# Stage A of the two-layer convolution kernel: blur evacuation moved to ScalarE, residual add moved to GpSimd, pipeline lags and the VectorE slot rearranged

A Trainium2 kernel in raw Bass, reviewed for correctness before it was run.

## The reference

~~~python
import numpy as np
import jax
import jax.numpy as jnp
def _softmax(x, axis=-1):
    return jax.nn.softmax(x, axis=axis)
def _gelu(x):
    return jax.nn.gelu(x, approximate=True)
def _silu(x):
    return jax.nn.silu(x)
def _sigmoid(x):
    return jax.nn.sigmoid(x)
def _layernorm(x, axis=-1, eps=1e-5):
    m = jnp.mean(x, axis=axis, keepdims=True)
    v = jnp.var(x, axis=axis, keepdims=True)
    return (x - m) / jnp.sqrt(v + eps)
def _scatter_add(tgt, idx, src, axis=0):
    return tgt.at[idx].add(src)
def _segment_sum(src, seg, n):
    return jax.ops.segment_sum(src, seg, n)
kernel_name = 'mk_conv_preact_d2_conv_nchw512_3983f2'
def setup_inputs(seed: int = 0):
    np.random.seed(seed)
    _w = jnp.asarray
    def _rec_inputs():
        import jax
        import jax.numpy as jnp
        _gk = jax.random.key(seed)
        x = 0.0002103 + 1 * jax.random.normal(jax.random.fold_in(_gk, 1), (16, 512, 64, 64), jnp.float32)
        return x
    x = _rec_inputs()
    def _L0_conv_setup():
        import jax, jax.numpy as jnp
        import numpy as np
        PAD0, PAD1 = (2, 1)
        def make_kernel(k1d):
            k = jnp.asarray(k1d, dtype=jnp.float32)
            k = k[None, :] * k[:, None]
            return k / k.sum()
        key = jax.random.key(seed)
        x = jax.random.normal(key, (16, 512, 64, 64), dtype=jnp.float32)
        kernel = make_kernel([1.0, 3.0, 3.0, 1.0])
        return {'x': x, 'kernel': kernel}
    _L0_conv_all = _L0_conv_setup()
    _L0_conv_in = {k: v for k, v in _L0_conv_all.items() if k in ('kernel', )}
    del _L0_conv_all
    def _L1_conv_setup():
        import jax, jax.numpy as jnp
        import numpy as np
        import math
        PERMS = ((0, 1, 2, 3, 4, 5, 6, 7), (3, 0, 1, 2, 5, 6, 7, 4), (2, 3, 0, 1, 6, 7, 4, 5), (1, 2, 3, 0, 7, 4, 5, 6), (4, 5, 6, 7, 0, 1, 2, 3), (5, 6, 7, 4, 3, 0, 1, 2), (6, 7, 4, 5, 2, 3, 0, 1), (7, 4, 5, 6, 1, 2, 3, 0))
        def d4_1x1(x, w):
            b, C, h, ww = x.shape
            cout, cin, _ = w.shape
            W = jnp.stack([w[..., jnp.array(p)] for p in PERMS], axis=1)
            xr = x.reshape(b, cin, 8, h, ww)
            y = jnp.einsum('ogif,bifhw->boghw', W, xr)
            return y.reshape(b, cout * 8, h, ww)
        def group_norm(x, gamma, beta, num_groups, eps=1e-05):
            b, C, h, w = x.shape
            xg = x.reshape(b, num_groups, C // num_groups, h, w)
            mean = xg.mean(axis=(2, 3, 4), keepdims=True)
            var = xg.var(axis=(2, 3, 4), keepdims=True)
            xn = ((xg - mean) / jnp.sqrt(var + eps)).reshape(b, C, h, w)
            return xn * gamma[None, :, None, None] + beta[None, :, None, None]
        def unfold_patches(x, k):
            b, C, h, w = x.shape
            p = (k - 1) // 2
            xp = jnp.pad(x, ((0, 0), (0, 0), (p, p), (p, p)))
            pats = jnp.stack([xp[:, :, i:i + h, j:j + w] for i in range(k) for j in range(k)], axis=2)
            return pats
        key = jax.random.key(seed)
        ks = jax.random.split(key, 4)
        b, H, W = (8, 56, 56)
        cin, cout, rr, k, gc = (64, 64, 2, 3, 16)
        cmid = cin // rr
        G = cout // gc
        x = jax.random.normal(ks[0], (b, cin * 8, H, W), jnp.float32)
        w_v = jax.random.normal(ks[1], (cout, cin, 8), jnp.float32) / math.sqrt(8 * cin / 2)
        w1 = jax.random.normal(ks[2], (cmid, cin, 8), jnp.float32) / math.sqrt(8 * cin / 2)
        gn_gamma = jnp.ones((cmid * 8,), jnp.float32)
        gn_beta = jnp.zeros((cmid * 8,), jnp.float32)
        w2 = jax.random.normal(ks[3], (k * k * G, cmid), jnp.float32) / math.sqrt(cmid)
        b2 = jnp.zeros((k * k * G,), jnp.float32)
        return {'x': x, 'w_v': w_v, 'w1': w1, 'gn_gamma': gn_gamma, 'gn_beta': gn_beta, 'w2': w2, 'b2': b2}
    _L1_conv_all = _L1_conv_setup()
    _L1_conv_in = {k: v for k, v in _L1_conv_all.items() if k in ('w_v', 'w1', 'gn_gamma', 'gn_beta', 'w2', 'b2', )}
    del _L1_conv_all
    return {
        "x": x,
        "L0_conv_kernel": _L0_conv_in["kernel"],
        "L1_conv_w_v": _L1_conv_in["w_v"],
        "L1_conv_w1": _L1_conv_in["w1"],
        "L1_conv_gn_gamma": _L1_conv_in["gn_gamma"],
        "L1_conv_gn_beta": _L1_conv_in["gn_beta"],
        "L1_conv_w2": _L1_conv_in["w2"],
        "L1_conv_b2": _L1_conv_in["b2"],
    }
def reference(x, L0_conv_kernel, L1_conv_w_v, L1_conv_w1, L1_conv_gn_gamma, L1_conv_gn_beta, L1_conv_w2, L1_conv_b2):
    import jax
    import jax.numpy as jnp
    def _L0_conv_ref(x, kernel):
        import jax, jax.numpy as jnp
        import numpy as np
        PAD0, PAD1 = (2, 1)
        def make_kernel(k1d):
            k = jnp.asarray(k1d, dtype=jnp.float32)
            k = k[None, :] * k[:, None]
            return k / k.sum()
        N, C, H, W = x.shape
        kh, kw = kernel.shape
        w = jnp.flip(kernel, (0, 1))[None, None]
        xr = x.reshape(N * C, 1, H, W)
        out = jax.lax.conv_general_dilated(xr, w, window_strides=(1, 1), padding=((PAD0, PAD1), (PAD0, PAD1)), dimension_numbers=('NCHW', 'OIHW', 'NCHW'))
        Ho = H + PAD0 + PAD1 - kh + 1
        Wo = W + PAD0 + PAD1 - kw + 1
        return out.reshape(N, C, Ho, Wo)
    def _L1_conv_ref(x, w_v, w1, gn_gamma, gn_beta, w2, b2):
        import jax, jax.numpy as jnp
        import numpy as np
        import math
        PERMS = ((0, 1, 2, 3, 4, 5, 6, 7), (3, 0, 1, 2, 5, 6, 7, 4), (2, 3, 0, 1, 6, 7, 4, 5), (1, 2, 3, 0, 7, 4, 5, 6), (4, 5, 6, 7, 0, 1, 2, 3), (5, 6, 7, 4, 3, 0, 1, 2), (6, 7, 4, 5, 2, 3, 0, 1), (7, 4, 5, 6, 1, 2, 3, 0))
        def d4_1x1(x, w):
            b, C, h, ww = x.shape
            cout, cin, _ = w.shape
            W = jnp.stack([w[..., jnp.array(p)] for p in PERMS], axis=1)
            xr = x.reshape(b, cin, 8, h, ww)
            y = jnp.einsum('ogif,bifhw->boghw', W, xr)
            return y.reshape(b, cout * 8, h, ww)
        def group_norm(x, gamma, beta, num_groups, eps=1e-05):
            b, C, h, w = x.shape
            xg = x.reshape(b, num_groups, C // num_groups, h, w)
            mean = xg.mean(axis=(2, 3, 4), keepdims=True)
            var = xg.var(axis=(2, 3, 4), keepdims=True)
            xn = ((xg - mean) / jnp.sqrt(var + eps)).reshape(b, C, h, w)
            return xn * gamma[None, :, None, None] + beta[None, :, None, None]
        def unfold_patches(x, k):
            b, C, h, w = x.shape
            p = (k - 1) // 2
            xp = jnp.pad(x, ((0, 0), (0, 0), (p, p), (p, p)))
            pats = jnp.stack([xp[:, :, i:i + h, j:j + w] for i in range(k) for j in range(k)], axis=2)
            return pats
        k, gc = (3, 16)
        b, _, h, w = x.shape
        cmid = w1.shape[0]
        G = w2.shape[0] // (k * k)
        t = jax.nn.relu(group_norm(d4_1x1(x, w1), gn_gamma, gn_beta, cmid))
        tr = t.reshape(b, cmid, 8, h, w)
        wgt = jnp.einsum('oi,bighw->boghw', w2, tr) + b2[None, :, None, None, None]
        wv = wgt.reshape(b, G, k, k, 8, h, w)
        s = [wv[:, :, :, :, g] for g in range(8)]
        sw = [jnp.swapaxes(s[g], 2, 3) for g in range(4, 8)]
        trans = [s[0], jnp.rot90(s[1], 1, (2, 3)), jnp.rot90(s[2], 2, (2, 3)), jnp.rot90(s[3], 3, (2, 3)), jnp.rot90(sw[0], 3, (2, 3)), jnp.rot90(sw[1], 2, (2, 3)), jnp.rot90(sw[2], 1, (2, 3)), sw[3]]
        wv = jnp.stack(trans, axis=4)
        wv = wv.reshape(b, G, k * k, 8, h, w)[:, :, None]
        wv = jnp.swapaxes(wv, 3, 4)
        xv = d4_1x1(x, w_v)
        pats = unfold_patches(xv, k).reshape(b, G, gc, 8, k * k, h, w)
        out = (wv * pats).sum(axis=4)
        return out.reshape(b, G * gc * 8, h, w)
    def _gn(v, G=32, eps=1e-5):
        B_, C_, H_, W_ = v.shape
        g = v.reshape(B_, G, C_ // G, H_, W_)
        m = jnp.mean(g, axis=(2, 3, 4), keepdims=True)
        s = jnp.var(g, axis=(2, 3, 4), keepdims=True)
        return ((g - m) / jnp.sqrt(s + eps)).reshape(v.shape)
    def _ln_c(v, eps=1e-6):
        m = jnp.mean(v, axis=1, keepdims=True)
        s = jnp.var(v, axis=1, keepdims=True)
        return (v - m) / jnp.sqrt(s + eps)
    def _ln_t(v, eps=1e-5):
        m = jnp.mean(v, axis=-1, keepdims=True)
        s = jnp.var(v, axis=-1, keepdims=True)
        return (v - m) / jnp.sqrt(s + eps)
    def _to_tokens(v):
        B_, C_, H_, W_ = v.shape
        return v.reshape(B_, C_, H_ * W_).transpose(0, 2, 1)
    def _from_tokens(t, like):
        B_, C_, H_, W_ = like.shape
        return t.transpose(0, 2, 1).reshape(B_, C_, H_, W_)
    x = x + _L0_conv_ref(_gn(x), L0_conv_kernel)
    x = x + _L1_conv_ref(_gn(x), L1_conv_w_v, L1_conv_w1, L1_conv_gn_gamma, L1_conv_gn_beta, L1_conv_w2, L1_conv_b2)
    return x
_drawn_inputs = setup_inputs
def setup_inputs(seed=0):
    import zlib
    import numpy as np
    out = dict(_drawn_inputs(seed))
    spreads = {'L1_conv_gn_gamma': (1.0, 0.2), 'L1_conv_gn_beta': (0.0, 0.1), 'L1_conv_b2': (0.0, 0.1)}
    factors = {}
    for name, (base, spread) in spreads.items():
        noise = np.random.default_rng([zlib.crc32(name.encode()), seed]).standard_normal(out[name].shape)
        drawn = base * np.exp(spread * noise) if base else spread * noise
        out[name] = jnp.asarray(drawn.astype(out[name].dtype))
    for name, factor in factors.items():
        out[name] = (out[name] * factor).astype(out[name].dtype)
    return out
~~~

## The kernel before

This version passed the check below.

Parts that the change does not touch are left out, as marked.

~~~python
from contextlib import ExitStack
import concourse.bass as bass
from concourse import mybir
F32, F16, I32 = mybir.dt.float32, mybir.dt.float16, mybir.dt.int32
ALU = mybir.AluOpType
ACT = mybir.ActivationFunctionType
AX_X = mybir.AxisListType.X
P = 128
B, C, H, W = 16, 512, 64, 64
HW = H * W
CG, CM, GR = 4, 16, 8
EPS = 1e-5
STEPS = CM // 2
GPS = CG
PAIRS = 2 * CG * GR // 2
TAPS0 = 4
XP = 68
X_RING, OUT_RING = 8, 4
SETUP_A = 3
N_RING = 4
BUILT = TAPS0
BANDS = 4
UNITS, UR = 4, 4
UPX = UR * W
KT = C // P
CMID = 32 * GR
MT = CMID // P
TAPS1 = 9
QM = 4
GRANS = CM // QM
VP = W + 2
BR = H // BANDS + 2
ROWS = [6, 4, 4, 4]
AHEAD = GRANS - 1
P_TAPS, D_TAPS = (0, 2, 4, 5, 7, 8), (1, 3, 6)
NP = len(P_TAPS)
ADD_AT = (4, 7)
FINISH_AT = 3
WV_BANKS = 5
ACC_RING = 4
LOAD_AT = {1: 0, 5: 1, 9: 2}
LOAD_LAST_AT = 15
NORMALIZE_AT = {2: 0, 6: 1, 10: 2}
ABOVE_AT = 9
RSTD_AT = (14, 4)
WHOLE = 2
SETUP = 4
# ... lines 48 to 50 left out
def program(nc, x, shifts, mean_a, kern, member_of, w1t, wvt, w2t, w2mask, b2t, gamma, beta, mean_b, out, x1):
    with ExitStack() as top:
        def sem(name, ctx=top):
            return ctx.enter_context(nc.semaphore(name))
        ps = top.enter_context(nc.psum_tensor("ps", [P, 8, 512], F32))
        x1_scale = top.enter_context(nc.sbuf_tensor("x1_scale", [P, B * KT], F32))
        x1_bias = top.enter_context(nc.sbuf_tensor("x1_bias", [P, B * KT], F32))
        with ExitStack() as ctx:
            stage_a(nc, ctx, sem, ps, x, shifts, mean_a, kern, member_of, x1, x1_scale, x1_bias)
        with ExitStack() as ctx:
            stage_b(nc, ctx, sem, ps, x1, w1t, wvt, w2t, w2mask, b2t, gamma, beta, mean_b, out, x1_scale, x1_bias)
def stage_a(nc, ctx, sem, ps, x, shifts, mean_a, kern, member_of, x1, x1_scale, x1_bias):
    def sb(name, shape, dtype=F32):
        return ctx.enter_context(nc.sbuf_tensor(name, shape, dtype))
    NS = B * STEPS
    x_in = sb("x_in", [P, X_RING, PAIRS * W])
    x_out = sb("x_out", [P, OUT_RING, PAIRS * W])
    xn = sb("xn", [P, N_RING, PAIRS * XP])
    shift_m = sb("shift_m", [P, TAPS0, P])
    band = sb("band", [P, TAPS0, P])
    kern_b = sb("kern_b", [P, TAPS0 * TAPS0])
    ones = sb("ones", [P, P])
    member = sb("member", [P, 2 * CG])
    power = sb("power", [P, GPS])
    table_s = sb("table_s", [P, B, STEPS * GPS])
    table_b = sb("table_b", [P, B, STEPS * GPS])
    pick = sb("pick", [P, B * KT, 2 * CG])
    six = sb("six", [P, 2 * GPS, 6])
    mv = sb("mv", [P, 2 * GPS, 2])
    dev = sb("dev", [P, 2 * GPS])
    spread = sb("spread", [P, 2 * GPS])
    var_eps = sb("var_eps", [P, 2 * GPS])
    norm_s = sb("norm_s", [P, 2, GPS])
    norm_b = sb("norm_b", [P, 2, GPS])
    const_in = sem("a_const_in")
    sp_apart, dve_apart = sem("a_sp_apart"), sem("a_dve_apart")
    setup = sem("a_setup")
    built = sem("built")
    x_loaded = [sem(f"x_loaded{r}") for r in range(X_RING)]
    x1_stored = [sem(f"x1_stored{r}") for r in range(OUT_RING)]
    x_added = sem("x_added")
    xn_ready = sem("xn_ready")
    blurred = sem("blurred")
    norm_ready = sem("norm_ready")
    local_done = sem("local_done")
    mean_done = sem("mean_done")
    spread_done = sem("spread_done")
    var_done = sem("var_done")
    var_eps_done = sem("var_eps_done")
    rstd_done = sem("rstd_done")
    rstd1_done = sem("rstd1_done")
    stats_chain = sem("stats_chain")
    table_done = sem("table_done")
    picked = sem("picked")
    MEAN_BANK, VAR_BANK = 4, 5
    BLUR_LAG, X1_LAG = 3, 4
    FIRST = BLUR_LAG + OUT_RING
    LAST = STEPS + X1_LAG + 1
    def has(i, k, lag=0):
        return not isinstance(i, int) or 0 <= i * STEPS + k - lag < NS
    def group(buf, pitch, width, lo, g):
        return buf.rearrange("p (m c h w) -> p m c h w", m=2, c=CG, w=pitch)[:, :, g, :, lo:lo + width]
    def where(i, k):
        return i + k // STEPS, k % STEPS
    def columns(i, k):
        return slice(0 if has(i, k) else GPS, 2 * GPS if has(i, k, X1_LAG) else GPS)
    def pipeline(engine, slot):
        for k in range(FIRST):
            slot(0, k)
        with engine.Fori(0, B - 1) as i:
            for k in range(FIRST, FIRST + STEPS):
                slot(i, k)
        for k in range(FIRST, LAST + 1):
            slot(B - 1, k)
    block = ctx.enter_context(nc.Block())
    @block.sync
    def _(sp):
        def load(i, k):
            img, s = where(i, k)
            sp.dma_start(x_in[:, k % X_RING, :], x[img, s]).then_inc(x_loaded[k % X_RING], 16)
        def store(i, k):
            img, s = where(i, k)
            src = x_out[:, k % OUT_RING, :].rearrange("p (m a w) -> p m a w", m=2, w=W)
            for m in range(2):
                dst = x1[img, (2 * s + m) * 32:(2 * s + m + 1) * 32].rearrange("(a t) h w -> (t h) a w", t=2)
                sp.dma_start(dst, src[:, m]).then_inc(x1_stored[k % OUT_RING], 16)
        def slot(i, k, more=True):
            wait_apart(sp, sp_apart, x_added, i * (STEPS * GPS) + GPS * (k + 1))
            store(i, k)
            if more:
                load(i, k + X_RING)
        load(0, 0)
        for dst, src in ((ones, mean_a), (kern_b, kern.partition_broadcast(P)), (shift_m, shifts),
                         (member, member_of)):
            sp.dma_start(dst[:], src).then_inc(const_in, 16)
        for k in range(1, X_RING):
            load(0, k)
        with sp.Fori(0, B - 1) as i:
            for k in range(STEPS):
                slot(i, k)
        for k in range(STEPS):
            slot(B - 1, k, more=False)
        for r in range(OUT_RING):
            sp.wait_ge(x1_stored[r], 32 * (NS // OUT_RING))
    @block.scalar
    def _(act):
        def normalize(i, k):
            r = k % N_RING
            act.wait_ge(norm_ready, i * STEPS + k + 1)
            if has(i, k, N_RING):
                act.wait_ge(blurred, i * (STEPS * GPS) + GPS * (k - N_RING + 1))
            for g in range(GPS):
                src = group(x_in[:, k % X_RING, :], W, W, 0, g)
                nc.scalar.activation(group(xn[:, r, :], XP, W, 2, g), src, ACT.Identity,
                                     bias=norm_b[:, k % 2, g:g + 1],
                                     scale=norm_s[:, k % 2, g:g + 1]).then_inc(xn_ready, 1)
        act.wait_ge(setup, SETUP_A)
        for k in range(N_RING):
            normalize(0, k)
        with act.Fori(0, B - 1) as i:
            for k in range(N_RING, N_RING + STEPS):
                normalize(i, k)
        for k in range(N_RING, STEPS):
            normalize(B - 1, k)
    @block.tensor
    def _(pe):
        def mean_over_partitions(i, k):
            c = columns(i, k)
            pe.wait_ge(local_done, i * STEPS + k + 1)
            nc.tensor.matmul(ps[:, MEAN_BANK, c], ones[:], mv[:, c, 0], start=True, stop=True)\
                .then_inc(mean_done, 1)
        def var_over_partitions(i, k):
            c = columns(i, k)
            pe.wait_ge(spread_done, i * STEPS + k + 1)
            nc.tensor.matmul(ps[:, VAR_BANK, c], ones[:], spread[:, c], start=True, stop=True)\
                .then_inc(var_done, 1)
        def blur(i, k, g):
            n = i * (STEPS * GPS) + GPS * k + g
            pe.wait_ge(xn_ready, n + 1)
            if has(i, k, 1):
                pe.wait_ge(x_added, n - GPS + 1)
            for v in range(TAPS0):
                mm = nc.tensor.matmul(ps[:, g, :], band[:, v, :], group(xn[:, k % N_RING, :], XP, W, v, g),
                                      start=(v == 0), stop=(v == TAPS0 - 1))
            mm.then_inc(blurred, 1)
        def slot(i, k):
            blurs = has(i, k, BLUR_LAG)
            if blurs:
                blur(i, k - BLUR_LAG, 0)
            if k >= 1 and (has(i, k, 1) or has(i, k, X1_LAG + 1)):
                var_over_partitions(i, k - 1)
            if blurs:
                blur(i, k - BLUR_LAG, 1)
                blur(i, k - BLUR_LAG, 2)
                blur(i, k - BLUR_LAG, 3)
            if has(i, k) or has(i, k, X1_LAG):
                mean_over_partitions(i, k)
        pe.wait_ge(const_in, 64)
        pe.wait_ge(built, BUILT)
        pipeline(pe, slot)
    @block.gpsimd
    def _(pool):
        nc.gpsimd.memset(power[:], -0.5).then_inc(setup, 1)
        rows = xn[:].rearrange("p r (a w) -> p (r a) w", w=XP)
        nc.gpsimd.memset(rows[:, :, 0:2], 0.0).then_inc(setup, 1)
        nc.gpsimd.memset(rows[:, :, 2 + W:], 0.0).then_inc(setup, 1)
        pool.wait_ge(setup, SETUP_A)
        def slot(i, k):
            if has(i, k, 1) or has(i, k, X1_LAG + 1):
                pool.wait_ge(var_eps_done, i * STEPS + k)
            if has(i, k, 1):
                if has(i, k, 3):
                    pool.wait_ge(xn_ready, i * (STEPS * GPS) + GPS * (k - 2))
                nc.gpsimd.tensor_tensor(norm_s[:, (k - 1) % 2, :], var_eps[:, 0:GPS], power[:], ALU.pow)\
                    .then_inc(rstd_done, 1)
            if has(i, k, X1_LAG + 1):
                img, s = where(i, k - X1_LAG - 1)
                nc.gpsimd.tensor_tensor(table_s[:, img, s * GPS:(s + 1) * GPS], var_eps[:, GPS:], power[:], ALU.pow)\
                    .then_inc(rstd1_done, 1)
        pipeline(pool, slot)
    @block.vector
    def _(dve):
        CHAIN = 3
        def chain_at(i, k, n):
            return i * (STEPS * CHAIN) + CHAIN * k + n
        def local_stats(buf, j):
            for g in range(GPS):
                last = nc.vector.bn_stats(six[:, j * GPS + g, :],
                                          buf.rearrange("p (m c w) -> p m c w", m=2, c=CG)[:, :, g, :])
            return last
        def aggregate(i, k):
            c = columns(i, k)
            wait_apart(dve, dve_apart, stats_chain, chain_at(i, k, 1))
            for g in range(c.start, c.stop):
                last = nc.vector.bn_aggr(mv[:, g, :], six[:, g, :])
            last.then_inc(local_done, 1)
        def spreads(i, k):
            c = columns(i, k)
            dve.wait_ge(local_done, i * STEPS + k + 1)
            dve.wait_ge(mean_done, i * STEPS + k + 1)
            nc.vector.tensor_tensor(dev[:, c], mv[:, c, 0], ps[:, MEAN_BANK, c], ALU.subtract)\
                .then_inc(stats_chain, 1)
            dve.wait_ge(stats_chain, chain_at(i, k, 2))
            nc.vector.tensor_tensor(dev[:, c], dev[:, c], dev[:, c], ALU.mult).then_inc(stats_chain, 1)
            dve.wait_ge(stats_chain, chain_at(i, k, 3))
            nc.vector.tensor_tensor(spread[:, c], dev[:, c], mv[:, c, 1], ALU.add).then_inc(spread_done, 1)
        def add_eps(i, k):
            c = columns(i, k)
            dve.wait_ge(var_done, i * STEPS + k + 1)
            nc.vector.tensor_scalar(var_eps[:, c], ps[:, VAR_BANK, c], EPS, None, ALU.add)\
                .then_inc(var_eps_done, 1)
        def offset(mean, rstd, dst, done):
            nc.vector.scalar_tensor_tensor(out=dst, in0=mean, scalar=-1.0, in1=rstd,
                                           op0=ALU.mult, op1=ALU.mult).then_inc(done, 1)
        def offsets(i, k):
            if has(i, k):
                dve.wait_ge(rstd_done, i * STEPS + k + 1)
                offset(ps[:, MEAN_BANK, 0:GPS], norm_s[:, k % 2, :], norm_b[:, k % 2, :], norm_ready)
            if has(i, k, X1_LAG):
                img, s = where(i, k - X1_LAG)
                dve.wait_ge(rstd1_done, i * STEPS + k - X1_LAG + 1)
                offset(ps[:, MEAN_BANK, GPS:2 * GPS], table_s[:, img, s * GPS:(s + 1) * GPS],
                       table_b[:, img, s * GPS:(s + 1) * GPS], table_done)
        def add_x(i, k, g):
            r = k % OUT_RING
            dve.wait_ge(blurred, i * (STEPS * GPS) + GPS * k + g + 1)
            if g == 0 and has(i, k, OUT_RING):
                dve.wait_ge(x1_stored[r], i * (32 * STEPS // OUT_RING) + 32 * (k // OUT_RING))
            nc.vector.tensor_tensor(group(x_out[:, r, :], W, W, 0, g).rearrange("p m h w -> p m (h w)"),
                                    ps[:, g, :].rearrange("p (m n) -> p m n", m=2),
                                    group(x_in[:, k % X_RING, :], W, W, 0, g).rearrange("p m h w -> p m (h w)"),
                                    ALU.add).then_inc(x_added, 1)
        def slot(i, k):
            now, now1 = has(i, k), has(i, k, X1_LAG)
            before = k >= 1 and (has(i, k, 1) or has(i, k, X1_LAG + 1))
            adds = has(i, k, BLUR_LAG)
            last = None
            if before:
                spreads(i, k - 1)
            if now:
                dve.wait_ge(x_loaded[k % X_RING], i * (16 * STEPS // X_RING) + 16 * (k // X_RING + 1))
                last = local_stats(x_in[:, k % X_RING, :], 0)
            if adds:
                add_x(i, k - BLUR_LAG, 0)
            if before:
                add_eps(i, k - 1)
            if now1:
                dve.wait_ge(x_added, i * (STEPS * GPS) + GPS * (k - X1_LAG + 1))
                last = local_stats(x_out[:, (k - X1_LAG) % OUT_RING, :], 1)
            if last is not None:
                last.then_inc(stats_chain, 1)
            if adds:
                add_x(i, k - BLUR_LAG, 1)
            if before:
                offsets(i, k - 1)
            if now or now1:
                aggregate(i, k)
            if adds:
                add_x(i, k - BLUR_LAG, 2)
                add_x(i, k - BLUR_LAG, 3)
        dve.wait_ge(const_in, 64)
        n = 0
        for u in range(TAPS0):
            for v in range(TAPS0):
                j = (TAPS0 - 1 - u) * TAPS0 + TAPS0 - 1 - v
                if u == 0:
                    last = nc.vector.tensor_scalar(band[:, v, :], shift_m[:, u, :], kern_b[:, j:j + 1], None, ALU.mult)
                else:
                    last = nc.vector.scalar_tensor_tensor(out=band[:, v, :], in0=shift_m[:, u, :],
                                                          scalar=kern_b[:, j:j + 1], in1=band[:, v, :],
                                                          op0=ALU.mult, op1=ALU.add)
            last.then_inc(built, 1)
            n += 1
            dve.wait_ge(built, n)
        pipeline(dve, slot)
        dve.wait_ge(table_done, NS)
        n = 0
        for table, dst in ((table_s, x1_scale), (table_b, x1_bias)):
            nc.vector.scalar_tensor_tensor(out=pick[:], in0=table[:].rearrange("p b (t e) -> p (b t) e", e=2 * CG),
                                           scalar=1.0, in1=member[:].unsqueeze(1).to_broadcast([P, B * KT, 2 * CG]),
                                           op0=ALU.mult, op1=ALU.mult)\
                .then_inc(picked, 1)
            n += 1
            dve.wait_ge(picked, n)
            nc.vector.tensor_reduce(dst[:], pick[:], AX_X, ALU.add).then_inc(picked, 1)
            n += 1
            dve.wait_ge(picked, n)
def stage_b(nc, ctx, sem, ps, x1, w1t, wvt, w2t, w2mask, b2t, gamma, beta, mean_b, out, x1_scale, x1_bias):
    def sb(name, shape, dtype=F32):
        return ctx.enter_context(nc.sbuf_tensor(name, shape, dtype))
    xm = sb("xm", [P, KT, BANDS * BR * W])
    xs = sb("xs", [P, KT, BANDS * UPX])
    t = sb("t", [P, MT, UNITS, BANDS * UPX])
    t_last = sb("t_last", [P, MT, BANDS * UPX])
    val = sb("val", [P, CM, UR + 2, VP])
    acc = sb("acc", [P, ACC_RING, QM * UPX])
    acc_d = sb("acc_d", [P, 2, QM * UPX])
    prod_p = sb("prod_p", [P, 2, QM * UPX])
    prod_d = sb("prod_d", [P, QM * UPX])
# ... lines 350 to 366 left out
    w1_in, const_in = sem("w1_in"), sem("b_const_in")
    sp_apart, act_apart, dve_apart = (sem(f"b_{e}_apart") for e in ("sp", "act", "dve"))
    setup = sem("b_setup")
    w2_built = sem("w2_built")
# ... lines 371 to 391 left out
    N_GRAN = UNITS * GRANS
    banks = [range(TAPS1)[2 * b:2 * b + 2] for b in range(WV_BANKS)]
    V_BANKS = [QM if n < GRANS else QM // 2 for n in range(N_GRAN)]
    OWN = 5
    LEAD_MM = 4 * UNITS + sum(V_BANKS[:AHEAD])
    PERIOD_MM = 4 * UNITS + sum(V_BANKS)
    CONV_AT = {1: (3, 0), 2: (0, 0), 4: (0, 1), 5: (3, 1), 6: (1, 0), 8: (1, 1), 10: (2, 0), 11: (2, 1)}
    def taps_of(tap):
        return ps[:, tap // 2, tap % 2 * UPX:(tap % 2 + 1) * UPX]
    def period_base(i):
        return i * PERIOD_MM + LEAD_MM
# ... lines 403 to 407 left out
    def t_end(i, u):
        if isinstance(i, int) and i == 0:
            return 4 * (u + 1)
        last = max(step for step, (unit, _) in CONV_AT.items() if unit == u)
# ... lines 412 to 420 left out
    def first(i, k=0):
        return isinstance(i, int) and i == 0 and k <= 0
    def xm_rows(kt, u):
        return xm[:, kt, :].rearrange("p (q n) -> p q n", q=BANDS)[:, :, W + u * UPX:W + (u + 1) * UPX]
# ... lines 425 to 428 left out
    def _(sp):
        def load_xm(i, u):
# ... lines 431 to 435 left out
            for kt in range(KT):
                src = x1[i, kt * P:(kt + 1) * P].rearrange("c (q r) w -> c q (r w)", q=BANDS)[
                    :, :, u * UPX:(u + 1) * UPX]
                sp.dma_start(xs_rows(kt) if u == UNITS - 1 else xm_rows(kt, u), src).then_inc(xm_loaded[u], 16)
        def load_resid(i, n):
            u, q4, r = (n // GRANS) % UNITS, n % GRANS, n % ACC_RING
# ... lines 442 to 444 left out
            for q in range(BANDS):
                src = x1[img].rearrange("(m e) h w -> e m (h w)", m=CM)[
                    :, q4 * QM:(q4 + 1) * QM, (q * 16 + u * UR) * W:(q * 16 + (u + 1) * UR) * W]
                dst = acc[32 * q:32 * q + 32, r, :].rearrange("p (m n) -> p m n", m=QM)
                sp.dma_start(dst, src).then_inc(resid_in[r], 16)
        def store(i, n):
            wait_apart(sp, sp_apart, summed, i * N_GRAN + n + 1)
# ... lines 452 to 455 left out
        load_xm(0, 1)
        for dst, src in ((w2, w2t), (wv, wvt), (blk, mean_b), (b2, b2t), (gam, gamma), (bet, beta)):
            sp.dma_start(dst[:], src).then_inc(const_in, 16)
        sp.dma_start(mask, w2mask).then_inc(const_in, 16)
        load_xm(0, 2)
# ... lines 461 to 464 left out
        def period(i, more=True, ahead=True, begin=False):
            for n in range(N_GRAN):
                if more and n in LOAD_AT:
                    load_xm(i + 1, LOAD_AT[n])
                if ahead and n == LOAD_LAST_AT:
                    load_xm(i + 2, UNITS - 1)
                if more or n + 2 < N_GRAN:
                    load_resid(i, n + 2)
                if not (begin and n == 0):
                    store(i, n - 1)
        period(0, begin=True)
        with sp.Fori(1, B - 2) as i:
            period(i)
        period(B - 2, ahead=False)
# ... lines 479 to 482 left out
    @block.tensor
    def _(pe):
        class Ring:
            base, n = 0, 0
        def take():
            if not (isinstance(Ring.base, int) and Ring.base == 0 and Ring.n < 2):
                pe.wait_ge(kept, Ring.base + Ring.n - 1)
            b = RING0 + Ring.n % 2
            Ring.n += 1
            return b
        def conv_t(i, u, halves):
            if u == UNITS - 1:
                pe.wait_ge(xs_ready, KT * (i + 1))
            else:
                pe.wait_ge(xm_ready, i * (KT * (UNITS - 1)) + KT * (u + 1))
            for m in halves:
                for h in range(2):
                    b = take()
                    for kt in range(KT):
                        rows = xs_rows(kt) if u == UNITS - 1 else xm_rows(kt, u)
                        mm = nc.tensor.matmul(ps[:, b, :], w1[:, kt, m * P:(m + 1) * P],
                                              rows[:, 2 * h:2 * h + 2, :], start=(kt == 0), stop=(kt == KT - 1))
                    mm.then_inc(mm_full, 1)
        def values(n, halves=(0, 1)):
            u, m0 = n // GRANS, n % GRANS * QM
            per = QM // V_BANKS[n]
            for m in range(m0 + halves[0] * QM // 2, m0 + (halves[-1] + 1) * QM // 2, per):
                b = take()
                for x in range(per):
                    row, at = (0 if u == 0 else u * UR + 2), x * ROWS[u] * W
                    for kt in range(KT):
                        for q in range(BANDS):
                            r0 = (q * BR + row) * W
                            mm = nc.tensor.matmul(ps[32 * q:32 * q + 32, b, at:at + ROWS[u] * W],
                                                  wv[:, kt, (m + x) * 32:(m + x + 1) * 32],
                                                  xm[:, kt, r0:r0 + ROWS[u] * W],
                                                  start=(kt == 0), stop=(kt == KT - 1), skip_group_check=True)
                mm.then_inc(mm_full, 1)
        def tap_weights(i, u):
            pe.wait_ge(t_ready, i * (MT * UNITS) + MT * (u + 1))
            for b in range(WV_BANKS):
                if not first(i, u):
                    pe.wait_ge(*product_done(i, GRANS * u - 1, banks[b][-1]))
                for tap in banks[b]:
                    for kt in range(MT):
# ... lines 528 to 534 left out
        def means(i):
            pe.wait_ge(t_local, i + 1)
            nc.tensor.matmul(ps[:, STAT_BANK, 0:MT], blk[:], mv[:, :, 0], start=True, stop=True).then_inc(t_mean, 1)
        def variances(i):
            pe.wait_ge(t_spread, i + 1)
            nc.tensor.matmul(ps[:, STAT_BANK, 8:8 + MT], blk[:], spread[:], start=True, stop=True)                .then_inc(t_var, 1)
        def lead(i):
            pe.wait_ge(xm_above, i + 1)
            values(0)
            means(i)
# ... lines 545 to 549 left out
            values(2, [1])
        pe.wait_ge(w1_in, 16)
        for u in range(UNITS):
            conv_t(0, u, range(MT))
        pe.wait_ge(const_in, 16 * 7)
        pe.wait_ge(setup, SETUP)
        pe.wait_ge(w2_built, 1)
        pe.wait_ge(xm_above, 1)
        values(0)
        means(0)
# ... lines 560 to 563 left out
        def period(i, more=True):
            Ring.base, Ring.n = i * PERIOD_MM, LEAD_MM
            for n in range(N_GRAN):
                if n % GRANS == GRANS - 1 and n < N_GRAN - 1:
                    tap_weights(i, n // GRANS + 1)
                if n + AHEAD == 2 * GRANS:
                    pe.wait_ge(xm_whole, WHOLE * (i + 1))
                if n + AHEAD < N_GRAN:
                    values(n + AHEAD)
                if more and n in CONV_AT:
                    u, half = CONV_AT[n]
                    conv_t(i + 1, u, [half])
            if more:
                lead(i + 1)
        period(0)
        with pe.Fori(1, B - 1) as i:
            period(i)
        period(B - 1, more=False)
    @block.scalar
    def _(act):
        class Ring:
            base, n = 0, 0
        def take():
            act.wait_ge(mm_full, Ring.base + Ring.n + 1)
            b = RING0 + Ring.n % 2
            Ring.n += 1
            return b
        def normalize(i, u):
            wait_apart(act, act_apart, xm_loaded[u], (i + 1) * (16 * KT))
            for kt in range(KT):
                v, done = (xs_rows(kt), xs_ready) if u == UNITS - 1 else (xm_rows(kt, u), xm_ready)
                nc.scalar.activation(v, v, ACT.Identity, bias=x1_bias[:, bass.ds(i * KT + kt, 1)],
                                     scale=x1_scale[:, bass.ds(i * KT + kt, 1)]).then_inc(done, 1)
        bands = xm[:].rearrange("p k (q n) -> p k q n", q=BANDS)
        last_rows = xs[:].rearrange("p k (q n) -> p k q n", q=BANDS)
        def rows_above(i):
            if not first(i):
                act.wait_ge(mm_full, values_end(i - 1, GRANS - 1))
            act.wait_ge(xs_ready, KT * (i + 1))
            nc.scalar.activation(bands[:, :, 1:, 0:W], last_rows[:, :, 0:BANDS - 1, UPX - W:], ACT.Copy)                .then_inc(xm_above, 1)
        def complete(i):
            if not first(i):
                act.wait_ge(mm_full, values_end(i - 1, N_GRAN - 1))
            act.wait_ge(xm_ready, (i + 1) * (KT * (UNITS - 1)))
            nc.scalar.activation(bands[:, :, 0:BANDS - 1, (BR - 1) * W:], bands[:, :, 1:, W:2 * W], ACT.Copy)                .then_inc(xm_whole, 1)
            lo = W + (UNITS - 1) * UPX
            nc.scalar.activation(bands[:, :, :, lo:lo + UPX], last_rows, ACT.Copy).then_inc(xm_whole, 1)
        def keep_t(i, u, halves):
            if u == UNITS - 1 and not first(i):
                act.wait_ge(t_ready, i * (MT * UNITS))
            for m in halves:
                for h in range(2):
                    b = take()
                    dst = (t_last[:, m, :] if u == UNITS - 1 else t[:, m, u, :])[:, 512 * h:512 * (h + 1)]
                    nc.scalar.activation(dst, ps[:, b, :], ACT.Copy).then_inc(kept, 1)
        def keep_values(i, n, halves=(0, 1)):
            u, m0 = n // GRANS, n % GRANS * QM
# ... lines 621 to 623 left out
            if not first(i, n - GRANS + 1):
                act.wait_ge(*granule_done(img, before))
            if u > 0:
                act.wait_ge(kept, values_end(i, n - GRANS, Ring.more))
                nc.scalar.activation(v[:, :, 0:2, 1:1 + W], v[:, :, 4:6, 1:1 + W], ACT.Copy).then_inc(halo_ready, 1)
            if not first(i, n - GRANS + 1):
                act.wait_ge(halo_ready, halo_count(i, n))
            for m in range(m0 + halves[0] * QM // 2, m0 + (halves[-1] + 1) * QM // 2, per):
                b = take()
                src = ps[:, b, 0:per * ROWS[u] * W].rearrange("p (m r w) -> p m r w", m=per, w=W)
                lo = 0 if u == 0 else 2
                nc.scalar.activation(val[:, m:m + per, lo:lo + ROWS[u], 1:1 + W], src, ACT.Copy)                    .then_inc(kept, 1)
        def tap_bias(i, u):
            for b in range(WV_BANKS):
                act.wait_ge(tap_mm, i * (UNITS * WV_BANKS) + WV_BANKS * u + b + 1)
                for tap in banks[b]:
                    last = nc.scalar.activation(taps_of(tap), taps_of(tap), ACT.Identity, bias=b2[:, tap:tap + 1])
                last.then_inc(tap_ready, 1)
        def relu(i, u):
            act.wait_ge(t_norm, i + 1)
            for m in range(MT):
                src = t_last[:, m, :] if u == UNITS - 1 else t[:, m, u, :]
                nc.scalar.activation(t[:, m, u, :], src, ACT.Relu, bias=t_bias[:, m:m + 1],
                                     scale=t_scale[:, m:m + 1]).then_inc(t_ready, 1)
        def lead(i):
            keep_values(i, 0)
# ... lines 650 to 656 left out
            relu(i, 2)
        act.wait_ge(setup, SETUP)
        Ring.more = True
        for u in range(UNITS):
            if u == 0:
                normalize(0, 0)
            if u < UNITS - 1:
                normalize(0, u + 1)
            keep_t(0, u, range(MT))
            if u == UNITS - 2:
                rows_above(0)
        keep_values(0, 0)
        relu(0, 0)
        act.wait_ge(const_in, 16 * 7)
        tap_bias(0, 0)
        keep_values(0, 1)
# ... lines 673 to 676 left out
        def period(i, more=True):
            Ring.base, Ring.n, Ring.more = i * PERIOD_MM, LEAD_MM, more
            for n in range(N_GRAN):
                u = n // GRANS
                if n % GRANS == GRANS - 1 and n < N_GRAN - 1:
                    tap_bias(i, u + 1)
                if more and n in NORMALIZE_AT:
                    normalize(i + 1, NORMALIZE_AT[n])
                if n + AHEAD < N_GRAN:
# ... lines 686 to 701 left out
    @block.gpsimd
    def _(pool):
        nc.gpsimd.memset(xm[:, :, 0:W], 0.0).then_inc(setup, 1)
        nc.gpsimd.memset(xm[:, :, (BANDS * BR - 1) * W:], 0.0).then_inc(setup, 1)
        nc.gpsimd.memset(power[:], -0.5).then_inc(setup, 1)
        nc.gpsimd.memset(val[:], 0.0).then_inc(setup, 1)
        pool.wait_ge(setup, SETUP)
        def t_rstd_of(i):
            pool.wait_ge(t_var_eps, i + 1)
            nc.gpsimd.tensor_tensor(rstd[:], var_eps[:], power[:], ALU.pow).then_inc(t_rstd, 1)
        t_rstd_of(0)
        def period(i, more=True):
            for n in range(N_GRAN):
                r = n % ACC_RING
                pool.wait_ge(resid_in[r], i * (64 * N_GRAN // ACC_RING) + 64 * (n // ACC_RING + 1))
                for j in range(NP):
                    k = NP * n + j
                    pool.wait_ge(p_ready, i * (NP * N_GRAN) + k + 1)
                    if not first(i, k):
                        pool.wait_ge(p_added, i * (NP * N_GRAN) + k)
                    nc.gpsimd.tensor_tensor(acc[:, r, :], acc[:, r, :], prod_p[:, k % 2, :], ALU.add)                        .then_inc(p_added, 1)
                    if more and (n, j) == RSTD_AT:
                        t_rstd_of(i + 1)
# ... lines 725 to 729 left out
    def _(dve):
# ... lines 731 to 737 left out
        CH = UNITS + 4
# ... lines 739 to 743 left out
        def t_spreads(i):
            dve.wait_ge(t_local, i + 1)
            dve.wait_ge(t_mean, i + 1)
            nc.vector.tensor_tensor(dev[:], mv[:, :, 0], ps[:, STAT_BANK, 0:MT], ALU.subtract).then_inc(t_chain, 1)
            dve.wait_ge(t_chain, i * CH + UNITS + 1)
            nc.vector.tensor_tensor(dev[:], dev[:], dev[:], ALU.mult).then_inc(t_chain, 1)
            dve.wait_ge(t_chain, i * CH + UNITS + 2)
            nc.vector.tensor_tensor(spread[:], dev[:], mv[:, :, 1], ALU.add).then_inc(t_spread, 1)
        def t_add_eps(i):
            dve.wait_ge(t_var, i + 1)
            nc.vector.tensor_scalar(var_eps[:], ps[:, STAT_BANK, 8:8 + MT], EPS, None, ALU.add)\
                .then_inc(t_var_eps, 1)
        def t_affine(i):
            dve.wait_ge(t_rstd, i + 1)
            nc.vector.tensor_tensor(t_scale[:], rstd[:], gam[:], ALU.mult).then_inc(t_chain, 1)
            dve.wait_ge(t_chain, i * CH + UNITS + 3)
            nc.vector.tensor_tensor(dev[:], t_scale[:], ps[:, STAT_BANK, 0:MT], ALU.mult).then_inc(t_chain, 1)
            dve.wait_ge(t_chain, i * CH + UNITS + 4)
            nc.vector.tensor_tensor(t_bias[:], bet[:], dev[:], ALU.subtract).then_inc(t_norm, 1)
        def finish(i, n):
            r = n % ACC_RING
            dve.wait_ge(p_added, i * (NP * N_GRAN) + NP * (n + 1))
            dve.wait_ge(own, i * (OWN * N_GRAN) + OWN * (n + 1))
            nc.vector.tensor_tensor(acc[:, r, :], acc[:, r, :], acc_d[:, n % 2, :], ALU.add)                .then_inc(summed, 1)
        def granule(i, n, inserts, more, previous=True):
            u, q4 = n // GRANS, n % GRANS
# ... lines 770 to 780 left out
            for tap in range(TAPS1):
# ... lines 782 to 797 left out
                if tap in ADD_AT:
                    dve.wait_ge(own, g_own + 2 * ADD_AT.index(tap) + 2)
                    nc.vector.tensor_tensor(acc_d[:, n % 2, :], acc_d[:, n % 2, :], prod_d[:], ALU.add)                        .then_inc(own, 1)
                if tap == FINISH_AT and previous:
                    finish(i, n - 1)
# ... lines 803 to 805 left out
        STATS_AT = [(6, 6, lambda i: t_stats(i, 0)), (8, 2, lambda i: t_stats(i, 3)), (10, 6, lambda i: t_stats(i, 1)),
# ... lines 807 to 832 left out
PERMS = ((0, 1, 2, 3, 4, 5, 6, 7), (3, 0, 1, 2, 5, 6, 7, 4), (2, 3, 0, 1, 6, 7, 4, 5), (1, 2, 3, 0, 7, 4, 5, 6),
         (4, 5, 6, 7, 0, 1, 2, 3), (5, 6, 7, 4, 3, 0, 1, 2), (6, 7, 4, 5, 2, 3, 0, 1), (7, 4, 5, 6, 1, 2, 3, 0))
def kernel(x, L0_conv_kernel, L1_conv_w_v, L1_conv_w1, L1_conv_gn_gamma, L1_conv_gn_beta, L1_conv_w2, L1_conv_b2):
# ... lines 836 to 875 left out
    aps = {n: nc.dram_tensor(n, v.shape, F32, kind="ExternalInput").ap() for n, v in arrays.items()}
    out = nc.dram_tensor("out", (B, UNITS * GRANS, P, QM * UPX), F32, kind="ExternalOutput").ap()
    x1 = nc.dram_tensor("x1", (B, C, H, W), F32, kind="Internal").ap()
# ... lines 879 to 883 left out
~~~

## The change

The change takes the residual add of stage A off VectorE, which carries the statistics chain. ScalarE now copies each blurred PSUM bank into `x_out` (`keep_blur`), interleaved with `normalize`, and GpSimd adds `x_in` in place (`add_x`). A new semaphore `blur_kept` links PE, ScalarE and GpSimd, and the second statistics pass is lagged one step further (`X1_LAG` 5). The VectorE slot is left with statistics only, and it publishes the local means of a step as early as it can.

~~~diff
--- before.py
+++ after.py
@@ -88,8 +88,9 @@
     built = sem("built")
     x_loaded = [sem(f"x_loaded{r}") for r in range(X_RING)]
     x1_stored = [sem(f"x1_stored{r}") for r in range(OUT_RING)]
     x_added = sem("x_added")
+    blur_kept = sem("blur_kept")
     xn_ready = sem("xn_ready")
     blurred = sem("blurred")
     norm_ready = sem("norm_ready")
     local_done = sem("local_done")
@@ -102,10 +103,10 @@
     stats_chain = sem("stats_chain")
     table_done = sem("table_done")
     picked = sem("picked")
     MEAN_BANK, VAR_BANK = 4, 5
-    BLUR_LAG, X1_LAG = 3, 4
-    FIRST = BLUR_LAG + OUT_RING
+    NORM_LAG, BLUR_LAG, ADD_LAG, X1_LAG = 2, 3, 4, 5
+    FIRST = BLUR_LAG + OUT_RING + 1
     LAST = STEPS + X1_LAG + 1
     def has(i, k, lag=0):
         return not isinstance(i, int) or 0 <= i * STEPS + k - lag < NS
     def group(buf, pitch, width, lo, g):
@@ -153,26 +154,33 @@
         for r in range(OUT_RING):
             sp.wait_ge(x1_stored[r], 32 * (NS // OUT_RING))
     @block.scalar
     def _(act):
-        def normalize(i, k):
+        def normalize(i, k, g):
             r = k % N_RING
-            act.wait_ge(norm_ready, i * STEPS + k + 1)
-            if has(i, k, N_RING):
-                act.wait_ge(blurred, i * (STEPS * GPS) + GPS * (k - N_RING + 1))
+            if g == 0:
+                act.wait_ge(norm_ready, i * STEPS + k + 1)
+                if has(i, k, N_RING):
+                    act.wait_ge(blurred, i * (STEPS * GPS) + GPS * (k - N_RING + 1))
+            nc.scalar.activation(group(xn[:, r, :], XP, W, 2, g), group(x_in[:, k % X_RING, :], W, W, 0, g),
+                                 ACT.Identity, bias=norm_b[:, k % 2, g:g + 1],
+                                 scale=norm_s[:, k % 2, g:g + 1]).then_inc(xn_ready, 1)
+        def keep_blur(i, k, g):
+            r = k % OUT_RING
+            if g == 0 and has(i, k, OUT_RING):
+                act.wait_ge(x1_stored[r], i * (32 * STEPS // OUT_RING) + 32 * (k // OUT_RING))
+                act.wait_ge(local_done, i * STEPS + k - OUT_RING + X1_LAG + 1)
+            act.wait_ge(blurred, i * (STEPS * GPS) + GPS * k + g + 1)
+            nc.scalar.activation(group(x_out[:, r, :], W, W, 0, g).rearrange("p m h w -> p m (h w)"),
+                                 ps[:, g, :].rearrange("p (m n) -> p m n", m=2), ACT.Copy).then_inc(blur_kept, 1)
+        def slot(i, k):
             for g in range(GPS):
-                src = group(x_in[:, k % X_RING, :], W, W, 0, g)
-                nc.scalar.activation(group(xn[:, r, :], XP, W, 2, g), src, ACT.Identity,
-                                     bias=norm_b[:, k % 2, g:g + 1],
-                                     scale=norm_s[:, k % 2, g:g + 1]).then_inc(xn_ready, 1)
+                if has(i, k, BLUR_LAG):
+                    keep_blur(i, k - BLUR_LAG, g)
+                if has(i, k, NORM_LAG):
+                    normalize(i, k - NORM_LAG, g)
         act.wait_ge(setup, SETUP_A)
-        for k in range(N_RING):
-            normalize(0, k)
-        with act.Fori(0, B - 1) as i:
-            for k in range(N_RING, N_RING + STEPS):
-                normalize(i, k)
-        for k in range(N_RING, STEPS):
-            normalize(B - 1, k)
+        pipeline(act, slot)
     @block.tensor
     def _(pe):
         def mean_over_partitions(i, k):
             c = columns(i, k)
@@ -187,9 +195,9 @@
         def blur(i, k, g):
             n = i * (STEPS * GPS) + GPS * k + g
             pe.wait_ge(xn_ready, n + 1)
             if has(i, k, 1):
-                pe.wait_ge(x_added, n - GPS + 1)
+                pe.wait_ge(blur_kept, n - GPS + 1)
             for v in range(TAPS0):
                 mm = nc.tensor.matmul(ps[:, g, :], band[:, v, :], group(xn[:, k % N_RING, :], XP, W, v, g),
                                       start=(v == 0), stop=(v == TAPS0 - 1))
             mm.then_inc(blurred, 1)
@@ -214,9 +222,19 @@
         rows = xn[:].rearrange("p r (a w) -> p (r a) w", w=XP)
         nc.gpsimd.memset(rows[:, :, 0:2], 0.0).then_inc(setup, 1)
         nc.gpsimd.memset(rows[:, :, 2 + W:], 0.0).then_inc(setup, 1)
         pool.wait_ge(setup, SETUP_A)
+        def add_x(i, k, g):
+            r = k % OUT_RING
+            pool.wait_ge(blur_kept, i * (STEPS * GPS) + GPS * k + g + 1)
+            out = group(x_out[:, r, :], W, W, 0, g).rearrange("p m h w -> p m (h w)")
+            nc.gpsimd.tensor_tensor(out, out, group(x_in[:, k % X_RING, :], W, W, 0, g)
+                                    .rearrange("p m h w -> p m (h w)"), ALU.add).then_inc(x_added, 1)
         def slot(i, k):
+            adds = has(i, k, ADD_LAG)
+            if adds:
+                add_x(i, k - ADD_LAG, 0)
+                add_x(i, k - ADD_LAG, 1)
             if has(i, k, 1) or has(i, k, X1_LAG + 1):
                 pool.wait_ge(var_eps_done, i * STEPS + k)
             if has(i, k, 1):
                 if has(i, k, 3):
@@ -226,8 +244,11 @@
             if has(i, k, X1_LAG + 1):
                 img, s = where(i, k - X1_LAG - 1)
                 nc.gpsimd.tensor_tensor(table_s[:, img, s * GPS:(s + 1) * GPS], var_eps[:, GPS:], power[:], ALU.pow)\
                     .then_inc(rstd1_done, 1)
+            if adds:
+                add_x(i, k - ADD_LAG, 2)
+                add_x(i, k - ADD_LAG, 3)
         pipeline(pool, slot)
     @block.vector
     def _(dve):
         CHAIN = 3
@@ -270,45 +291,28 @@
                 img, s = where(i, k - X1_LAG)
                 dve.wait_ge(rstd1_done, i * STEPS + k - X1_LAG + 1)
                 offset(ps[:, MEAN_BANK, GPS:2 * GPS], table_s[:, img, s * GPS:(s + 1) * GPS],
                        table_b[:, img, s * GPS:(s + 1) * GPS], table_done)
-        def add_x(i, k, g):
-            r = k % OUT_RING
-            dve.wait_ge(blurred, i * (STEPS * GPS) + GPS * k + g + 1)
-            if g == 0 and has(i, k, OUT_RING):
-                dve.wait_ge(x1_stored[r], i * (32 * STEPS // OUT_RING) + 32 * (k // OUT_RING))
-            nc.vector.tensor_tensor(group(x_out[:, r, :], W, W, 0, g).rearrange("p m h w -> p m (h w)"),
-                                    ps[:, g, :].rearrange("p (m n) -> p m n", m=2),
-                                    group(x_in[:, k % X_RING, :], W, W, 0, g).rearrange("p m h w -> p m (h w)"),
-                                    ALU.add).then_inc(x_added, 1)
         def slot(i, k):
             now, now1 = has(i, k), has(i, k, X1_LAG)
             before = k >= 1 and (has(i, k, 1) or has(i, k, X1_LAG + 1))
-            adds = has(i, k, BLUR_LAG)
             last = None
             if before:
                 spreads(i, k - 1)
             if now:
                 dve.wait_ge(x_loaded[k % X_RING], i * (16 * STEPS // X_RING) + 16 * (k // X_RING + 1))
                 last = local_stats(x_in[:, k % X_RING, :], 0)
-            if adds:
-                add_x(i, k - BLUR_LAG, 0)
             if before:
                 add_eps(i, k - 1)
             if now1:
                 dve.wait_ge(x_added, i * (STEPS * GPS) + GPS * (k - X1_LAG + 1))
                 last = local_stats(x_out[:, (k - X1_LAG) % OUT_RING, :], 1)
             if last is not None:
                 last.then_inc(stats_chain, 1)
-            if adds:
-                add_x(i, k - BLUR_LAG, 1)
+            if now or now1:
+                aggregate(i, k)
             if before:
                 offsets(i, k - 1)
-            if now or now1:
-                aggregate(i, k)
-            if adds:
-                add_x(i, k - BLUR_LAG, 2)
-                add_x(i, k - BLUR_LAG, 3)
         dve.wait_ge(const_in, 64)
         n = 0
         for u in range(TAPS0):
             for v in range(TAPS0):
~~~

## The check

The check is the build for the chip, then a run in the instruction-level simulator with its race detector on. The run must end, and the outputs must be finite and agree with the reference within bounds. The ways it can end:

A. it passes
B. a data race: two accesses to the same memory (SBUF, PSUM or DRAM) that nothing orders, a PSUM bank conflict among them
C. a semaphore race: a wait that different increments can meet, or an increment or clear that is not ordered with a wait and can change what the wait sees
D. deadlock or hang: instructions wait on each other for ever, whether the build finds the cycle, the simulator stops, or the run times out
E. NaN or inf turns up in an output or on the way
F. wrong values: finite, but they differ from the reference by more than the check allows
G. a read of memory that was never written or still holds another tile's data, or an access out of bounds
H. the build refuses the kernel: no space, an operand or instruction that the hardware rules do not allow, or a check of the builder such as low-precision accumulation
I. the chip stops the program with an error

## The review, before the run

Steps are numbered n = 8i + k. The new constants give `FIRST` = 8 and `LAST` = 14. `pipeline` therefore runs slots 0..7, then 8..127 in the loop, then 128..134.

**MEAN_BANK (PSUM bank 4), the least trusted place.**
- Writer: `mean_over_partitions(n)` on PE, into `ps[:, MEAN_BANK, c]`. Bank 4 is fixed, with no second copy.
- Readers on VectorE: `spreads(n)` and `offsets(n)`, both run in slot n+1. `offset(ps[:, MEAN_BANK, 0:GPS], ...)` and the `GPS:2 * GPS` call both read the bank.
- The PE write for step n waits only on `pe.wait_ge(local_done, i * STEPS + k + 1)`, which the last `bn_aggr` of `aggregate(n)` raises.
- In the old slot, `offsets(i, k - 1)` stood before `aggregate(i, k)`. The `local_done` increment therefore also meant that the mean of step n-1 had been consumed.
- In the new slot `aggregate(i, k)` comes first, so `local_done` reaches n+1 while `offsets(n-1)` is still to come.

The other PE waits in slot n do not restore the order.
- `blur(n-3, g)` needs `xn_ready` up to 4(n-3)+4 and `blur_kept` of step n-4.
- `var_over_partitions(n-1)` needs `spread_done` ≥ n, which comes from the start of the VectorE slot.
- None of these depends on `offsets(n-1)`, whose result `norm_ready` = n is first used by `normalize(n-1)`, in ScalarE slot n+1.

Slot 1 with numbers: VectorE runs `spreads(0)`, the statistics of step 1, `add_eps(0)` and `aggregate(1)`, so `local_done` = 2. It then waits in `offsets(0)` for `rstd_done` ≥ 1 from GpSimd. PE has no blur yet. After `var_over_partitions(0)` it sees `local_done` ≥ 2 and writes the means of step 1 over columns 0:4. `offset` for step 0 reads those same columns with nothing ordering the two.

This repeats in later slots, including on columns 4:8. It is a write against a read of the same PSUM bytes by two engines. The Trainium skill's PSUM page says the hardware does not arbitrate such accesses to one bank and quadrant. The stale mean would shift values only slightly, since group means of this input are near zero. The race report is therefore the more certain failure.

**Checked and found ordered.**
- Banks 0..3: `blur(n, g)` waits `blur_kept` ≥ 4(n-1)+g+1, and `keep_blur` waits `blurred` ≥ 4n+g+1.
- `x_out`, ring of 4: `keep_blur(n)` waits for the store of n-4 (`x1_stored`). It also waits `local_done` ≥ n+2, the aggregate of slot n+1, which is where `local_stats` reads step n-4. GpSimd waits `blur_kept`; SP and VectorE wait `x_added`.
- `x_in`, ring of 8: the reload waits `x_added` of the same step, which follows its statistics and normalization through the chain.
- `xn`, ring of 4: `normalize(n)` waits `blurred` of step n-4.
- `norm_s`/`norm_b`, ring of 2: GpSimd waits `xn_ready` ≥ 4(k-2) before it rewrites the slot; the VectorE write follows `rstd_done`.
- `mv` and `six`: `spreads(n-1)` waits `mean_done` and `local_done` before slot n rewrites them, and `aggregate(n)` waits `stats_chain` of slot n's last `bn_stats`, which follows the reads of `mv` in `spreads(n-1)`, before it rewrites `mv`.
- VAR_BANK and `spread`: `add_eps(n-1)` runs before `spreads(n)`. `var_eps` is rewritten only after `offsets` has waited for both pow results.
- `stats_chain`: the 3n+1, 3n+2, 3n+3 numbering is unchanged by the reordering.

**Counts.** `blur_kept`, `x_added` and `xn_ready` each end at 512. `rstd1_done` in slot n is n-5, as `offsets(n-1)` expects. Slot 134 is empty because 134 - 6 = 128 fails `has`.

**Deadlock.** VectorE slot n needs GpSimd up to the middle of slot n. That needs ScalarE slot n-1, which needs PE slot n-1 and VectorE slot n-2. No cycle appears.

**Build and operands.** GpSimd touches only SBUF, as it must. The ScalarE copy reads fp32 PSUM and writes fp32 SBUF through views that the old add already used. One extra semaphore is small. Padding columns and ring buffers are written before they are read.

Chances: A 3%, B 90%, C 1%, D 2%, E 0.5%, F 2%, G 0.5%, H 0.5%, I 0.5%.

Forecast: B.

## The result

The version failed with a data race.

~~~text
PsumBankConflict: PSUM bank conflict (core 0): DVE READ(ps) and the earlier PE WRITE(ps) both use PSUM bank 4, partitions 0-31, and nothing orders them: the earlier instruction is PE instruction #3 and engine DVE is only synchronized with PE instructions through #2. Two engines may not access one 2048-byte PSUM bank within the same 32-partition quadrant at the same time, reads included and whether or not their bytes overlap (here partitions 0-127 on PE and 0-127 on DVE): the bank is one single-ported RAM per partition and the hardware does not arbitrate. On trn2 the NEFF runs to completion and NRT reports TRAINIUM_NC_ERROR_TYPE_PSUM_COLLISION (NRT_EXEC_COMPLETED_WITH_ERR, code 1004), a colliding read can return corrupted data and a colliding Activation or DVE write is mostly dropped; measured for every pairing of a PE write, an Activation read or write and a DVE read or write in one block, clean across quadrants and across banks. Order the two with a semaphore wait, or put them on different banks. (neuron-cc's scheduler fences such pairs, in a pass concourse does not run; Tile serializes the accesses to each PSUM bank.)
Prior Instruction I-624 :  PE Matmult wait:S[local_done]>=2 out=[dt.float32@ps_set+2048:[[4096, 128], [1, 4]]] in=[dt.float32@mv_set:[[16, 128], [2, 4]], dt.float32@ones_set:[[128, 128], [1, 128]]] start_tensor_calc=True stop_tensor_calc=True tile_size=(128, 128) tile_position=(0, 0)  update:S[mean_done]++1
Current Instruction I-1577 : DVE TensorScalarPtr wait:S[rstd_done]>=1 out=[dt.float32@norm_b_set:[[8, 128], [1, 4]]] in=[dt.float32@ps_set+2048:[[4096, 128], [1, 4]], -1, dt.float32@norm_s_set:[[8, 128], [1, 4]]] op0=AluOpType.mult reverse0=False op1=AluOpType.mult reverse1=False apply_transpose=False is_tensor_scalar_addr=False is_scalar_tensor_tensor=True is_tensor_tensor_scan=False negate_second_output=False  update:S[norm_ready]++1
~~~

## The repair

A later version passed the same check. Against the failing version:

~~~diff
--- before.py
+++ after.py
@@ -97,19 +97,19 @@
     mean_done = sem("mean_done")
     spread_done = sem("spread_done")
     var_done = sem("var_done")
     var_eps_done = sem("var_eps_done")
     rstd_done = sem("rstd_done")
     rstd1_done = sem("rstd1_done")
     stats_chain = sem("stats_chain")
     table_done = sem("table_done")
     picked = sem("picked")
-    MEAN_BANK, VAR_BANK = 4, 5
+    MEAN_BANKS, VAR_BANK = (4, 6), 5
     NORM_LAG, BLUR_LAG, ADD_LAG, X1_LAG = 2, 3, 4, 5
     FIRST = BLUR_LAG + OUT_RING + 1
     LAST = STEPS + X1_LAG + 1
     def has(i, k, lag=0):
         return not isinstance(i, int) or 0 <= i * STEPS + k - lag < NS
     def group(buf, pitch, width, lo, g):
         return buf.rearrange("p (m c h w) -> p m c h w", m=2, c=CG, w=pitch)[:, :, g, :, lo:lo + width]
     def where(i, k):
         return i + k // STEPS, k % STEPS
@@ -179,19 +179,19 @@
                 if has(i, k, NORM_LAG):
                     normalize(i, k - NORM_LAG, g)
         act.wait_ge(setup, SETUP_A)
         pipeline(act, slot)
     @block.tensor
     def _(pe):
         def mean_over_partitions(i, k):
             c = columns(i, k)
             pe.wait_ge(local_done, i * STEPS + k + 1)
-            nc.tensor.matmul(ps[:, MEAN_BANK, c], ones[:], mv[:, c, 0], start=True, stop=True)\
+            nc.tensor.matmul(ps[:, MEAN_BANKS[k % 2], c], ones[:], mv[:, c, 0], start=True, stop=True)\
                 .then_inc(mean_done, 1)
         def var_over_partitions(i, k):
             c = columns(i, k)
             pe.wait_ge(spread_done, i * STEPS + k + 1)
             nc.tensor.matmul(ps[:, VAR_BANK, c], ones[:], spread[:, c], start=True, stop=True)\
                 .then_inc(var_done, 1)
         def blur(i, k, g):
             n = i * (STEPS * GPS) + GPS * k + g
             pe.wait_ge(xn_ready, n + 1)
@@ -263,40 +263,40 @@
             c = columns(i, k)
             wait_apart(dve, dve_apart, stats_chain, chain_at(i, k, 1))
             for g in range(c.start, c.stop):
                 last = nc.vector.bn_aggr(mv[:, g, :], six[:, g, :])
             last.then_inc(local_done, 1)
         def spreads(i, k):
             c = columns(i, k)
             dve.wait_ge(local_done, i * STEPS + k + 1)
             dve.wait_ge(mean_done, i * STEPS + k + 1)
-            nc.vector.tensor_tensor(dev[:, c], mv[:, c, 0], ps[:, MEAN_BANK, c], ALU.subtract)\
+            nc.vector.tensor_tensor(dev[:, c], mv[:, c, 0], ps[:, MEAN_BANKS[k % 2], c], ALU.subtract)\
                 .then_inc(stats_chain, 1)
             dve.wait_ge(stats_chain, chain_at(i, k, 2))
             nc.vector.tensor_tensor(dev[:, c], dev[:, c], dev[:, c], ALU.mult).then_inc(stats_chain, 1)
             dve.wait_ge(stats_chain, chain_at(i, k, 3))
             nc.vector.tensor_tensor(spread[:, c], dev[:, c], mv[:, c, 1], ALU.add).then_inc(spread_done, 1)
         def add_eps(i, k):
             c = columns(i, k)
             dve.wait_ge(var_done, i * STEPS + k + 1)
             nc.vector.tensor_scalar(var_eps[:, c], ps[:, VAR_BANK, c], EPS, None, ALU.add)\
                 .then_inc(var_eps_done, 1)
         def offset(mean, rstd, dst, done):
             nc.vector.scalar_tensor_tensor(out=dst, in0=mean, scalar=-1.0, in1=rstd,
                                            op0=ALU.mult, op1=ALU.mult).then_inc(done, 1)
         def offsets(i, k):
             if has(i, k):
                 dve.wait_ge(rstd_done, i * STEPS + k + 1)
-                offset(ps[:, MEAN_BANK, 0:GPS], norm_s[:, k % 2, :], norm_b[:, k % 2, :], norm_ready)
+                offset(ps[:, MEAN_BANKS[k % 2], 0:GPS], norm_s[:, k % 2, :], norm_b[:, k % 2, :], norm_ready)
             if has(i, k, X1_LAG):
                 img, s = where(i, k - X1_LAG)
                 dve.wait_ge(rstd1_done, i * STEPS + k - X1_LAG + 1)
-                offset(ps[:, MEAN_BANK, GPS:2 * GPS], table_s[:, img, s * GPS:(s + 1) * GPS],
+                offset(ps[:, MEAN_BANKS[k % 2], GPS:2 * GPS], table_s[:, img, s * GPS:(s + 1) * GPS],
                        table_b[:, img, s * GPS:(s + 1) * GPS], table_done)
         def slot(i, k):
             now, now1 = has(i, k), has(i, k, X1_LAG)
             before = k >= 1 and (has(i, k, 1) or has(i, k, X1_LAG + 1))
             last = None
             if before:
                 spreads(i, k - 1)
             if now:
                 dve.wait_ge(x_loaded[k % X_RING], i * (16 * STEPS // X_RING) + 16 * (k // X_RING + 1))
~~~

## Why

The fault is the new order at the end of the VectorE slot. The old slot ran `offsets(i, k - 1)` and then `aggregate(i, k)`. The new one runs

`if now or now1:` / `aggregate(i, k)` / `if before:` / `offsets(i, k - 1)`.

All means went to one PSUM bank: `mean_over_partitions` wrote `ps[:, MEAN_BANK, c]`, with `MEAN_BANK` fixed at 4. Its only wait is `pe.wait_ge(local_done, i * STEPS + k + 1)`. The last `bn_aggr` of `aggregate` raises `local_done`. In the old order that increment also said that `offsets` had finished reading the previous step's mean. No wait stated this; the position in the slot carried it. After the swap the increment comes before the read.

The tool's waits fix the trip.
- `wait:S[local_done]>=2` is `mean_over_partitions(0, 1)`, since 0 * 8 + 1 + 1 = 2.
- `wait:S[rstd_done]>=1` is `offsets(0, 0)`, which VectorE runs in slot 1.

In slot 1 VectorE runs `spreads(0, 0)`, the local statistics of step 1, `add_eps(0, 0)` and `aggregate(0, 1)`. `local_done` is now 2. VectorE then waits in `offsets(0, 0)` for GpSimd's pow. PE is already free to write the means of step 1 over columns 0:4, the columns that `offset(ps[:, MEAN_BANK, 0:GPS], ...)` is about to read.

PE's first matmuls in code order are `mean_over_partitions(0, 0)`, `var_over_partitions(0, 0)` and `mean_over_partitions(0, 1)`. This fits the message's #3. VectorE's last wait on PE was `var_done` in `add_eps`, which fits "through #2". No other PE wait in slot 1 depends on `offsets(0, 0)`.

The two accesses share bytes as well as a bank. If PE lands first, step 0 gets its offset from the mean of step 1. From slot 6 on, columns 4:8 are exposed in the same way through `table_b`.

The repair alternates the bank: `MEAN_BANKS, VAR_BANK = (4, 6), 5`, indexed by `k % 2` in the matmul, in `spreads` and in both `offset` calls. Every step now reads the bank that its own matmul wrote.

The next write to that bank is two steps later. `mean_over_partitions(0, 2)` waits for `local_done` of 3, raised by `aggregate(0, 2)` in slot 2. That comes after `offsets(0, 0)`, in slot 1, in VectorE's order. `STEPS` is 8, so the parity carries over from image to image and round the loop. Stage A uses banks 0 to 3 for the blur and 5 for the variance, so 6 was free.

This is a cure. It gives the mean the lifetime that the new order needs, and it removes the wrong-mean hazard together with the conflict. No line of the repair is spare, because the writer and all three readers must change together. It leaves alone `keep_blur`, GpSimd's `add_x`, `blur_kept` and the lags, and the repaired version passes with all of them in place.

Putting `offsets` back before `aggregate` should also restore the order, at the price of holding `local_done` behind GpSimd's pow (not run).

The evidence does not settle whether the output would have left its bounds, since the run stopped at the conflict. Nor is a version shown with only the swap applied to the old kernel.

## On a chip

Yes, it can do harm on a chip. The Trainium skill's PSUM page says that a PE write and a VectorE read meeting in one bank and quadrant are not arbitrated: the run ends with status 1004 and the read may return wrong data. By the code, if they miss each other in time and PE writes first, the offset silently uses the next step's mean; how the timing falls on a chip was not run.

## The review in hindsight

The review named the fault, the two instructions and the first trip on which they meet, and chose the right letter.

The deciding step was to ask what the increment had meant before the move: "The `local_done` increment therefore also meant that the mean of step n-1 had been consumed." It then went through every other PE wait of the slot (`xn_ready`, `blur_kept`, `spread_done`) and showed that none depends on `offsets(n-1)`. The tool gives the other half with its count of PE instructions: VectorE had not waited for PE's #3 either.

One word is wrong, "stale" in "The stale mean would shift values only slightly". The hazard is a mean that is too new, since PE can overwrite step n-1's mean with that of step n before `offsets` reads it. The forecast does not rest on this word, and the size of the shift stays unmeasured.

## What to carry to other kernels

When instructions move within one engine's stream, list what each semaphore increment implied through the instructions ahead of it, beyond the result it is attached to. If a read now comes after the increment that lets another engine overwrite its source, look for another wait that orders the two, or give the buffer a second copy. For PSUM, count by bank and by 32-partition quadrant, since reads collide there too. With two copies, confirm that the second-next write is released only after the last read, and that the index parity survives the loop.
